# A change to a kernel

A Trainium2 kernel in raw Bass. Each change is traced through the code before it is run; then its result is given, and at the end why.

## The inputs

From the reference program:

~~~python
kernel_name = 'mk_vit_tower_d1_tok_img768_r4_87a2d4'
~~~

The reference program's inputs, by name, type and shape:

~~~text
x: float32 [16, 3, 96, 96]
L0_tok_proj_w: float32 [192, 768]
L0_tok_proj_b: float32 [192]
L0_tok_cls_token: float32 [1, 1, 192]
L0_tok_pos_embedding: float32 [1, 37, 192]
L0_attn_W_qkv: float32 [192, 576]
L0_attn_W_proj: float32 [192, 192]
L0_attn_b_proj: float32 [192]
L0_attn_gamma: float32 [192]
L0_attn_beta: float32 [192]
L0_attn_random_features: float32 [64, 16]
L0_ffn_router_w: float32 [8, 192]
L0_ffn_w1: float32 [8, 192, 768]
L0_ffn_w2: float32 [8, 768, 192]
~~~

## The kernel

This version passes the check below. Parts that the changes do not touch are left out, as marked.

~~~python
from contextlib import ExitStack
import numpy as np
import concourse.bass as bass
from concourse import mybir
from concourse.alu_op_type import AluOpType as ALU
ACT = mybir.ActivationFunctionType
AX = mybir.AxisListType
F32 = mybir.dt.float32
F32R = mybir.dt.float32r
B, C, IMG, PATCH = 16, 3, 96, 16
NP = (IMG // PATCH) ** 2
N = NP + 1
TOK = B * N
HALF = TOK // 2
D = 192
DR = D - 128
KC = PATCH * PATCH * C // 128
T = -(-TOK // 128)
TP = 128 * T
LAST = TOK - 128 * (T - 1)
H, DH, M = 12, 16, 64
PAIRS = H // 2
HG = 4
NG = H // HG
IT = 3
S = -(-B // IT)
VW = DH + 1
E, F = 8, 768
FC = F // 128
WB = 2 * 128 + D
LN_EPS = 1e-5
DEN_EPS = 1e-6
QKV = NG * 128 + D
A_QK, A_V, A_RF, A_MASK = 0, NG * 128, QKV, QKV + HG * M
A_END = A_MASK + 4
B_P, B_R, B_GAM, B_BET, B_TRI = 0, D, D + E, 2 * D + E, 3 * D + E
B_END = B_TRI + E * E
R_QK, R_V, R_P, R_R = 0, NG * 128, NG * 128 + D, NG * 128 + 2 * D
R_END = R_R + E
def vit_tower(nc, xT, embed_w, pos_w, ident_w, att_a, att_b, att_r, expert_w, out):
    ctx = ExitStack()
    with ctx:
        def sb(name, shape, dt=F32):
            return ctx.enter_context(nc.sbuf_tensor(name, shape, dt))
        def psum(name, shape):
            return ctx.enter_context(nc.psum_tensor(name, shape, F32))
        def sem(name):
            return ctx.enter_context(nc.semaphore(name))
        tokP = psum("tokP", [128, 2, 512])
        turnP = psum("turnP", [128, 2, 512])
        featP = psum("featP", [128, 2, 2, 512])
        ident = sb("ident", [128, 128])
        wa = sb("wa", [128, A_END])
        wb = sb("wb", [128, B_END])
        wr = sb("wr", [DR + 1, R_END])
# ... lines 56 to 88 left out
        def early_sb(name, shape, dt=F32):
            return attention.enter_context(nc.sbuf_tensor(name, shape, dt))
        with ExitStack() as embedding:
            x_sb = embedding.enter_context(nc.sbuf_tensor("x_sb", [128, T, KC * 128], F32))
            embed_sb = embedding.enter_context(nc.sbuf_tensor("embed_sb", [128, KC, D], F32))
            pos_sb = embedding.enter_context(nc.sbuf_tensor("pos_sb", [N + 2, D + TP], F32))
        qp = early_sb("qp", [128, PAIRS, TOK])
        qa = early_sb("qa", [128, NG, TOK])
        ka = early_sb("ka", [128, NG, TOK])
# ... lines 98 to 101 left out
        w_in_h = early_sb("w_in_h", [128, 2, QKV], F32R)
        w_in_l = early_sb("w_in_l", [128, 2, QKV], F32R)
# ... lines 104 to 113 left out
        wa_landed = sem("wa_landed")
        wb_landed = sem("wb_landed")
        wr_landed = sem("wr_landed")
# ... lines 117 to 129 left out
        hb_ready = sem("hb_ready")
        xn_ready = sem("xn_ready")
        turned = sem("turned")
        win_high = sem("win_high")
        win_split = sem("win_split")
        xT_high = sem("xT_high")
        xT_split = sem("xT_split")
        x2_ready = sem("x2_ready")
        qk_done = sem("qk_done")
        q_copied = sem("q_copied")
        k_copied = sem("k_copied")
        q_ready = sem("q_ready")
        k_ready = sem("k_ready")
        v_done = sem("v_done")
        vm_ready = sem("vm_ready")
        kproj_done = sem("kproj_done")
        qproj_done = sem("qproj_done")
        kp_ready = sem("kp_ready")
        qp_ready = sem("qp_ready")
        kv_done = sem("kv_done")
        kv_low = sem("kv_low")
        kv_high = sem("kv_high")
        att_done = sem("att_done")
        bank_cleared = sem("bank_cleared")
        nmr_ready = sem("nmr_ready")
        xn2_ready = sem("xn2_ready")
# ... lines 156 to 163 left out
        hid_ready = sem("hid_ready")
        down_done = sem("down_done")
        summed = sem("summed")
        res_ready = sem("res_ready")
        dve_step = sem("dve_step")
        def y_tile(t):
            return featP[:, t // 2, t % 2, 0:D] if t < 4 else tokP[:, 1, 0:D]
        block = ctx.enter_context(nc.Block())
        @block.sync
        def _(sp):
            for half in range(2):
                c, w = KC * 128 // 2, KC * D // 2
                sp.dma_start(embed_sb[:].rearrange("p c d -> p (c d)")[:, w * half:w * (half + 1)],
                             embed_w[:, w * half:w * (half + 1)]).then_inc(embed_landed[half], 16)
                sp.dma_start(x_sb[:, 0, c * half:c * (half + 1)], xT[0][:, c * half:c * (half + 1)]).then_inc(first_landed[half], 16)
            sp.dma_start(pos_sb[:], pos_w).then_inc(pos_landed, 16)
            sp.dma_start(x_sb[:, 1, :], xT[1]).then_inc(x_landed[1], 16)
            sp.dma_start(ident[:], ident_w).then_inc(ident_landed, 16)
            sp.dma_start(x_sb[:, 2, :], xT[2]).then_inc(x_landed[2], 16)
            sp.dma_start(x_sb[:, 3, :], xT[3]).then_inc(x_landed[3], 16)
            sp.dma_start(wr[:], att_r).then_inc(wr_landed, 16)
            sp.dma_start(x_sb[:, 4, :], xT[4]).then_inc(x_landed[4], 16)
            sp.dma_start(wa[:], att_a).then_inc(wa_landed, 16)
            sp.dma_start(wb[:], att_b).then_inc(wb_landed, 16)
            for k in range(2):
                sp.dma_start(w_raw[:, k].rearrange("p c w -> p (c w)"), expert_w[k]).then_inc(w_landed[k], 16)
            def load(k, u):
                sp.wait_ge(w_split, (k - 1) * FC)
                src = expert_w[k] if isinstance(k, int) else expert_w[bass.ds(k, 1)].rearrange("k p w -> (k p) w")
                sp.dma_start(w_raw[:, u].rearrange("p c w -> p (c w)"), src).then_inc(w_landed[u], 16)
            sp.wait_ge(w_split, 2 * FC)
            with sp.Fori(1, E // 2) as i:
                load(i * 2, 0)
                load(i * 2 + 1, 1)
            load(E, 0)
            for t in range(T):
                n = 128 if t < T - 1 else LAST
                sp.wait_ge(res_ready, t + 1)
                sp.dma_start(out[128 * t:128 * t + n, :], res[0:n, t, :]).then_inc(out_stored, 16)
            sp.wait_ge(out_stored, 16 * T)
        @block.gpsimd
        def _(pool):
            nc.gpsimd.memset(mhalf[:], -0.5).then_inc(pool_const, 1)
            nc.gpsimd.memset(kv[:], 0.0).then_inc(pool_const, 1)
            nc.gpsimd.memset(oTa[:, TOK:TP], 0.0).then_inc(pool_const, 1)
            nc.gpsimd.memset(oTb[0:DR, TOK:TP], 0.0).then_inc(pool_const, 1)
            pool.wait_ge(pool_const, 4)
            nc.gpsimd.memset(oTb[DR:DR + 1, :], 1.0).then_inc(pool_const, 1)
            pool.wait_ge(pool_const, 5)
            def inverse_root(norm, t):
                pool.wait_ge(ve_ready[norm], t + 1)
                nc.gpsimd.tensor_tensor(rstd[:, norm, t:t + 1], ve[:, norm, t:t + 1], mhalf[:], ALU.pow).then_inc(rstd_ready[norm], 1)
            for t in range(T):
                inverse_root(0, t)
            pool.wait_ge(wb_landed, 16)
            for t in range(T):
                nc.gpsimd.tensor_tensor(hb[:, t, :], h[:, t, :], wb[:, B_BET:B_BET + D], ALU.add).then_inc(hb_ready, 1)
            for t in range(T + 1):
                if t < T:
                    inverse_root(1, t)
                if t >= 1:
                    inverse_root(2, t - 1)
        @block.scalar
        def _(act):
            for t in range(T + 1):
                if t < T:
                    act.wait_ge(embed_done, t + 1)
                    nc.scalar.copy(h[:, t, :], tokP[:, t % 2, 0:D]).then_inc(h_ready, 1)
                if t >= 1:
                    act.wait_ge(turned, t)
                    c = slice(128 * (t - 1), 128 * t)
                    nc.scalar.copy(xh[:, 0, c], turnP[:, (t - 1) % 2, 0:128]).then_inc(xT_high, 1)
                    nc.scalar.copy(xh[0:DR, 1, c], turnP[0:DR, (t - 1) % 2, 128:256]).then_inc(xT_high, 1)
                if t == 2:
                    act.wait_ge(wr_landed, 16)
                    for at in (0, DR):
                        nc.scalar.copy(w_in_h[at:at + DR, 1, :], wr[0:DR, R_QK:R_QK + QKV]).then_inc(win_high, 1)
                if t == 3:
                    act.wait_ge(wa_landed, 16)
                    nc.scalar.copy(w_in_h[:, 0, :], wa[:, A_QK:A_QK + QKV]).then_inc(win_high, 1)
            for i in range(2 * NG):
                n, g = i // NG, i % NG
                c = slice(HALF * n, HALF * (n + 1))
                act.wait_ge(qk_done, i + 1)
                nc.scalar.copy(ka[0:64, g, c], featP[64:128, (i // 2) % 2, i % 2, 0:HALF]).then_inc(k_copied, 1)
                act.wait_ge(k_copied, i + 1)
                nc.scalar.activation(ka[64:128, g, c], ka[0:64, g, c], ACT.Square).then_inc(k_ready, 1)
            def kv_rows_high(s):
                n = min(IT, B - IT * s)
                act.wait_ge(kv_done, s + 1)
                nc.scalar.activation(
                    kv[64:128, IT * s:IT * s + n, :, VW:2 * VW].rearrange("p i h v -> p h i v"),
                    turnP[64:128].rearrange("p b (h c) -> p (b h) c", c=128)[:, 0:PAIRS, 0:2 * VW * n].rearrange("p h (i v) -> p h i v", i=n)[:, :, :, VW:2 * VW],
                    ACT.Copy, scale=1.0 / M).then_inc(kv_high, 1)
            def high(k, u, j, cols=slice(0, WB)):
                nc.scalar.copy(wh[:, u, j, cols], w_raw[:, u, j, cols]).then_inc(w_high, 1)
            act.wait_ge(pool_const, 5)
            act.wait_ge(w_landed[0], 16)
            act.wait_ge(w_landed[1], 16)
            for s in range(S):
                rows = min(IT, B - IT * s) * N
                act.wait_ge(kproj_done, s + 1)
                if s >= 2:
                    act.wait_ge(kv_done, s - 1)
                nc.scalar.activation(kp[0:rows, s % 2, :], featP[0:rows, 0].rearrange("p b c -> p (b c)")[:, 0:H * M], ACT.Exp).then_inc(kp_ready, 1)
                act.wait_ge(qproj_done, s + 1)
                nc.scalar.activation(qp[:, s, :].rearrange("p (n t) -> p n t", n=2), featP[:, 1, :, 0:HALF], ACT.Exp).then_inc(qp_ready, 1)
                if s >= 1:
                    kv_rows_high(s - 1)
                high(0, 0, s, slice(0, 256))
                high(1, 1, s)
            kv_rows_high(S - 1)
            def take_oT(k):
                act.wait_ge(o_turned, k + 1)
                c = slice(4 * N * k, 4 * N * (k + 1))
                for dst, at, rows in ((oTa, 0, 128), (oTb, 256, DR)):
                    nc.scalar.copy(dst[0:rows, c].rearrange("p (i n) -> p i n", n=N),
                                   turnP[0:rows, k % 2, at:at + 256].rearrange("p (i n) -> p i n", n=64)[:, :, 0:N]).then_inc(oT_ready, 1)
            for k in range(4):
                take_oT(k)
            for t in range(T + 1):
                if t < T:
                    act.wait_ge(nmr_ready, t + 1)
                    nc.scalar.activation(xn2[:, t, 0:D], res[:, t, :], ACT.Identity, bias=nmr[:, t:t + 1],
                                         scale=rstd[:, 2, t:t + 1]).then_inc(xn2_ready, 1)
                    nc.scalar.activation(xn2[:, t, D:256], res[:, t, 128:D], ACT.Identity, bias=nmr[:, t:t + 1],
                                         scale=rstd[:, 2, t:t + 1]).then_inc(xn2_ready, 1)
                if t >= 1:
                    act.wait_ge(turned, T + t)
                    c = slice(128 * (t - 1), 128 * t)
                    src = turnP[:, (t - 1) % 2, 0:256].rearrange("p (h n) -> p h n", h=2)
                    nc.scalar.copy(xh[:, :, c], src).then_inc(x2_high, 1)
                    nc.scalar.copy(x2[:, :, c], src).then_inc(x2_ready, 1)
            act.wait_ge(lg_ready, 1)
            nc.scalar.activation(pe_[:], lg[:], ACT.Exp).then_inc(pexp_ready, 1)
            def gelu(e, u, j, first=False):
                act.wait_ge(up_done, e * FC + j + 1)
                src = featP[:, j % 2, :, 0:HALF]
                nc.scalar.activation(hh[:, u, j, 0:TOK].rearrange("p (n t) -> p n t", n=2), src, ACT.Gelu_apprx_tanh)
                if not (first and j < 2):
                    act.wait_ge(hid_split, e * FC + j - 1)
                nc.scalar.activation(act_full[:, j % 2, :].rearrange("p (n t) -> p n t", n=2), src,
                                     ACT.Gelu_apprx_tanh).then_inc(hid_ready, 1)
            def stage(e, u, first=False):
                act.wait_ge(w_landed[u], (e - u) * 8 + 32)
                act.wait_ge(up_done if first else down_done, FC if first else e * T)
                for j in range(FC):
                    high(e + 2, u, j)
                    gelu(e + 1, 1 - u, j)
# ... lines 313 to 319 left out
        def _(pe):
            def keep_clock(n, bank=0):
                for _ in range(n):
                    pe.matmul(tokP[:, bank, 256:384], spare[:], spare[:], start=True, stop=True)
            pe.wait_ge(spare_ready, 1)
            keep_clock(8)
            def turn(t):
                pe.wait_ge(xn_ready, t + 1)
                if t >= 2:
                    pe.wait_ge(xT_split, 2 * (t - 1))
                pe.transpose(turnP[:, t % 2, 0:128], xn1[:, t, 0:128], ident[:])
                pe.transpose(turnP[0:DR, t % 2, 128:256], xn1[:, t, 128:D], ident[:]).then_inc(turned, 1)
            for t in range(T):
                if t < T:
# ... lines 334 to 342 left out
                    if t == 0:
                        pe.wait_ge(pos_landed, 16)
                    pe.matmul(tokP[:, t % 2, 0:D], pos_sb[:, D + 128 * t:D + 128 * (t + 1)], pos_sb[:, 0:D], start=False, stop=True).then_inc(embed_done, 1)
                if t == 2:
                    pe.wait_ge(ident_landed, 16)
                if t >= 2:
                    turn(t - 2)
            def values(s):
                rows = min(IT, B - IT * s) * N
                c = slice(IT * N * s, IT * N * s + rows)
                v = slice(NG * 128, QKV)
                if s >= 2:
                    pe.wait_ge(vm_ready, s - 1)
                terms = [(xh[:, 0, c], w_in_h[:, 0, v]), (xh[:, 0, c], w_in_l[:, 0, v]), (xl[:, c], w_in_h[:, 0, v]),
                         (xh[:, 1, c], w_in_h[:, 1, v]),
                         (xh[0:DR, 1, c], w_in_l[0:DR, 1, v])]
                for k, (x, weights) in enumerate(terms):
                    mm = pe.matmul(tokP[0:rows, s % 2, 0:D], x, weights, start=(k == 0), stop=(k == len(terms) - 1))
                mm.then_inc(v_done, 1)
            pe.wait_ge(win_split, 2)
            pe.wait_ge(win_high, 3)
            pe.wait_ge(xT_split, 4)
            pe.wait_ge(h_ready, T)
            values(0)
            values(1)
            for i in range(2 * NG):
                n, g = i // NG, i % NG
                if i in (1, 2):
                    turn(T - 3 + i)
                pe.wait_ge(xT_split, 2 * (3 if n == 0 else T))
                if i >= 4:
                    pe.wait_ge(q_copied, i - 3)
                    pe.wait_ge(k_copied, i - 3)
                c = slice(HALF * n, HALF * (n + 1))
                bank = featP[:, (i // 2) % 2, i % 2, 0:HALF]
                w = slice(128 * g, 128 * (g + 1))
                terms = [(w_in_h[:, 0, w], xh[:, 0, c]), (w_in_h[:, 0, w], xl[:, c]), (w_in_l[:, 0, w], xh[:, 0, c]),
                         (w_in_h[:, 1, w], xh[:, 1, c]), (w_in_l[0:DR, 1, w], xh[0:DR, 1, c])]
                for k, (weights, x) in enumerate(terms):
                    mm = pe.matmul(bank, weights, x, start=(k == 0), stop=(k == len(terms) - 1))
                mm.then_inc(qk_done, 1)
            def key_sums(s):
                n = min(IT, B - IT * s)
                pe.wait_ge(kp_ready, s + 1)
                pe.wait_ge(vm_ready, s + 1)
                if s >= 1:
                    pe.wait_ge(kv_low, s)
                    pe.wait_ge(kv_high, s)
                for p in range(PAIRS):
                    mm = pe.matmul(turnP[:, p // 4, 128 * (p % 4):128 * (p % 4) + 2 * VW * n].rearrange("p (i v) -> p i v", i=n),
                                   kp[0:n * N, s % 2, 128 * p:128 * (p + 1)],
                                   vm[0:n * N, s % 2, 0:n, 2 * p:2 * p + 2, :].rearrange("p i h v -> p i (h v)"), start=True, stop=True)
                mm.then_inc(kv_done, 1)
            for s in range(S):
                rows = min(IT, B - IT * s) * N
                c = slice(IT * N * s, IT * N * s + rows)
                if s == 0:
                    pe.wait_ge(k_ready, 2 * NG)
                    pe.wait_ge(q_ready, 2 * NG)
                else:
                    pe.wait_ge(kp_ready, s)
                for g in range(NG):
                    mm = pe.matmul(featP[0:rows, 0, g // 2, 256 * (g % 2):256 * (g % 2) + HG * M], ka[:, g, c], wa[:, A_RF:A_RF + HG * M], start=True, stop=True)
                mm.then_inc(kproj_done, 1)
                if s >= 1:
                    pe.wait_ge(qp_ready, s)
                for n in range(2):
                    mm = pe.matmul(featP[:, 1, n, 0:HALF], wa[:, A_RF + 128 * (s % 2):A_RF + 128 * (s % 2 + 1)],
                                   qa[:, s // 2, HALF * n:HALF * (n + 1)], start=True, stop=True)
                mm.then_inc(qproj_done, 1)
                if s >= 1:
                    key_sums(s - 1)
                if s + 2 < S:
                    values(s + 2)
            key_sums(S - 1)
            pe.wait_ge(qp_ready, S)
            pe.wait_ge(kv_low, S)
            pe.wait_ge(kv_high, S)
            pe.wait_ge(bank_cleared, 1)
            def router(t):
                pe.wait_ge(x2_ready, t + 1)
                c = slice(128 * t, 128 * (t + 1))
                logits = tokP[:, 0, E * t:E * (t + 1)]
                pe.matmul(logits, x2[:, 0, c], wb[:, B_R:B_R + E], start=True, stop=False)
                pe.matmul(logits, x2[0:DR, 1, c], wr[0:DR, R_R:R_R + E], start=False, stop=True).then_inc(router_done, 1)
            def project(t):
                if t == 0:
                    pe.wait_ge(wb_landed, 16)
                if t == T - 1:
                    pe.wait_ge(vm_ready, S)
                pe.wait_ge(oT_ready, 2 * (-(-min(128 * (t + 1), TOK) // (4 * N))))
                c = slice(128 * t, 128 * (t + 1))
                y = y_tile(t)
                pe.matmul(y, ident[:], xn1[:, t, :], start=True, stop=False)
                pe.matmul(y, oTa[:, c], wb[:, B_P:B_P + D], start=False, stop=False)
                pe.matmul(y, oTb[:, c], wr[:, R_P:R_P + D], start=False, stop=True).then_inc(y_done, 1)
            def turn_o(k):
                pe.wait_ge(o_ready, k + 1)
                if k >= 2:
                    pe.wait_ge(oT_ready, 2 * (k - 1))
                for gg in range(2):
                    f = o[:, k, H * gg:H * (gg + 1), :].rearrange("p h d -> p (h d)")
                    pe.transpose(turnP[:, k % 2, 128 * gg:128 * (gg + 1)], f[:, 0:128], ident[:])
                    mm = pe.transpose(turnP[0:DR, k % 2, 256 + 128 * gg:256 + 128 * (gg + 1)], f[:, 128:D], ident[:])
                mm.then_inc(o_turned, 1)
            for k in range(4):
                for gg in range(2):
                    for half in range(2):
                        b = 4 * k + 2 * gg + half
                        for p in range(PAIRS):
                            at = 2 * VW * (PAIRS * gg + p)
                            mm = pe.matmul(featP[64 * half:64 * half + N, k // 2, k % 2, at:at + 2 * VW],
                                           qp[:, p, N * b:N * (b + 1)], kv[:, b, p, :], start=True, stop=True)
                mm.then_inc(att_done, 1)
                if k >= 1:
                    turn_o(k - 1)
                if k >= 2:
                    project(k - 2)
            turn_o(3)
            for t in range(2, T):
                project(t)
# ... lines 464 to 473 left out
            def up(e, u, j, first=False, halves=(0, 1)):
                pe.wait_ge(w_split, 2 * j + 1 if first else e * FC + j + 1)
                if not (first and j < 2):
                    pe.wait_ge(hid_ready, e * FC + j - 1)
                a, b = slice(0, 128), slice(128, 256)
                terms = [(wh[:, u, j, a], xh[:, 0]), (wh[:, u, j, a], xl[:]), (wl[:, u, j, a], xh[:, 0]),
                         (wh[:, u, j, b], xh[:, 1]),
# ... lines 481 to 485 left out
                if 1 in halves:
                    mm.then_inc(up_done, 1)
            def down(e, u, t, first=False):
                if t == 0:
# ... lines 490 to 500 left out
                for j in range(FC):
                    pe.matmul(tokP[0:n, bank, 0:2 * D].rearrange("p (k d) -> p k d", k=2), hh[:, u, j, c], whl[:, 1 - u, j, :, w],
                              start=(j == 0), stop=(j == FC - 1), skip_group_check=True)
                    mm = pe.matmul(tokP[0:n, bank, 0:D], hl[:, u, j, c], wh[:, 1 - u, j, w], start=False, stop=(j == FC - 1), skip_group_check=True)
                mm.then_inc(down_done, 1)
            def stage(e, u, first=False):
                for j in range(FC):
                    up(e + 1, 1 - u, j)
                    if j >= 1:
                        down(e, u, j - 1, first)
# ... lines 511 to 526 left out
        def _(dve):
            steps = [0]
            def mark(ins):
                steps[0] += 1
                ins.then_inc(dve_step, 1)
                return steps[0]
            def link(ins):
                dve.wait_ge(dve_step, mark(ins))
            def moments(norm, t, src):
                link(nc.vector.bn_stats(stat[:, norm, t, :], src))
                link(nc.vector.bn_aggr(mv[:, norm, t, :], stat[:, norm, t, :]))
                add_eps(norm, t)
            def add_eps(norm, t):
                nc.vector.tensor_scalar(ve[:, norm, t:t + 1], mv[:, norm, t, 1:2], LN_EPS, None, ALU.add).then_inc(ve_ready[norm], 1)
            def normalise(norm, t, src, dst):
                dve.wait_ge(rstd_ready[norm], t + 1)
                nc.vector.tensor_scalar(dst[:, t, :], src[:, t, :], mv[:, norm, t, 0:1], rstd[:, norm, t:t + 1],
                                        ALU.subtract, ALU.mult).then_inc(xn_ready, 1)
            nc.vector.memset(spare[:], 0.0).then_inc(spare_ready, 1)
            nc.vector.memset(featP[:, :, :, HALF:2 * H * VW], 0.0).then_inc(bank_cleared, 1)
            for t in range(T + 2):
                if t < T:
                    dve.wait_ge(h_ready, t + 1)
                    moments(0, t, h[:, t, :])
                if 1 <= t <= T:
                    normalise(0, t - 1, h, xn1)
                if t >= 2:
                    c = slice(128 * (t - 2), 128 * (t - 1))
                    dve.wait_ge(xT_high, 2 * (t - 1))
                    nc.vector.tensor_tensor(xl[:, c], turnP[:, t % 2, 0:128], xh[:, 0, c].bitcast(F32), ALU.subtract).then_inc(xT_split, 1)
                    nc.vector.tensor_tensor(xh[DR:128, 1, c], turnP[0:DR, t % 2, 128:256], xh[0:DR, 1, c].bitcast(F32),
                                            ALU.subtract).then_inc(xT_split, 1)
                if t == 2:
                    dve.wait_ge(win_high, 1)
                    nc.vector.tensor_tensor(w_in_l[0:DR, 1, :], wr[0:DR, R_QK:R_QK + QKV], w_in_h[0:DR, 1, :].bitcast(F32),
                                            ALU.subtract).then_inc(win_split, 1)
                if t == 3:
                    dve.wait_ge(win_high, 3)
                    nc.vector.tensor_tensor(w_in_l[:, 0, :], wa[:, A_QK:A_QK + QKV], w_in_h[:, 0, :].bitcast(F32),
                                            ALU.subtract).then_inc(win_split, 1)
                if t == 4:
                    for u in range(2):
                        nc.vector.tensor_copy(vm[:, u, :, :, DH:VW].rearrange("p i h v -> p i (h v)"),
                                              wa[0:IT * N, A_MASK:A_MASK + IT].unsqueeze(2).broadcast_to([IT * N, IT, H]))
            for i in range(2 * NG):
                n, g = i // NG, i % NG
                c = slice(HALF * n, HALF * (n + 1))
                dve.wait_ge(qk_done, i + 1)
                nc.vector.tensor_copy(qa[0:64, g, c], featP[0:64, (i // 2) % 2, i % 2, 0:HALF]).then_inc(q_copied, 1)
                dve.wait_ge(q_copied, i + 1)
                nc.vector.tensor_tensor(qa[64:128, g, c], qa[0:64, g, c], qa[0:64, g, c], ALU.mult).then_inc(q_ready, 1)
            def mask_values(s):
                n = min(IT, B - IT * s)
                rows = n * N
                dve.wait_ge(v_done, s + 1)
                if s >= 2:
                    dve.wait_ge(kv_done, s - 1)
                nc.vector.tensor_tensor(
                    vm[0:rows, s % 2, 0:n, :, 0:DH],
                    tokP[0:rows, s % 2, 0:D].rearrange("p (h d) -> p h d", d=DH).unsqueeze(1).broadcast_to([rows, n, H, DH]),
                    wa[0:rows, A_MASK:A_MASK + n].unsqueeze(2).unsqueeze(3).broadcast_to([rows, n, H, DH]),
                    ALU.mult).then_inc(vm_ready, 1)
            def kv_rows_low(s):
                n = min(IT, B - IT * s)
                dve.wait_ge(kv_done, s + 1)
                nc.vector.tensor_scalar(
                    kv[0:64, IT * s:IT * s + n, :, 0:VW].rearrange("p i h v -> p h i v"),
                    turnP[0:64].rearrange("p b (h c) -> p (b h) c", c=128)[:, 0:PAIRS, 0:2 * VW * n].rearrange("p h (i v) -> p h i v", i=n)[:, :, :, 0:VW],
                    1.0 / M, None, ALU.mult).then_inc(kv_low, 1)
            def low(k, u, j, cols=slice(0, WB)):
                dve.wait_ge(w_high, 2 * j + k + 1 if isinstance(k, int) and k < 2 else k * FC + j + 1)
                nc.vector.tensor_tensor(wl[:, u, j, cols], w_raw[:, u, j, cols], wh[:, u, j, cols].bitcast(F32), ALU.subtract).then_inc(w_split, 1)
            dve.wait_ge(pool_const, 5)
            for s in range(S):
                mask_values(s)
                if s >= 1:
                    kv_rows_low(s - 1)
                    low(0, 0, s - 1, slice(0, 256))
                    low(1, 1, s - 1)
            kv_rows_low(S - 1)
            low(0, 0, S - 1, slice(0, 256))
            low(1, 1, S - 1)
            for k in range(4):
                dve.wait_ge(att_done, k + 1)
                both = featP[:, k // 2, k % 2, 0:2 * H * VW].rearrange("p (h v) -> p h v", v=VW)
                link(nc.vector.tensor_scalar(den[:, k, :].unsqueeze(2), both[:, :, DH:VW], DEN_EPS, None, ALU.add))
                link(nc.vector.reciprocal(rden[:, k, :], den[:, k, :]))
                nc.vector.tensor_tensor(o[:, k], both[:, :, 0:DH], rden[:, k, :].unsqueeze(2).broadcast_to([128, 2 * H, DH]),
                                        ALU.mult).then_inc(o_ready, 1)
            dve.wait_ge(wb_landed, 16)
            dve.wait_ge(hb_ready, T)
            def x2_low(t):
                c = slice(128 * t, 128 * (t + 1))
                dve.wait_ge(x2_ready, t + 1)
                nc.vector.tensor_tensor(xl[:, c], x2[:, 0, c], xh[:, 0, c].bitcast(F32), ALU.subtract)
                nc.vector.tensor_tensor(xh[64:128, 1, c], x2[64:128, 1, c], xh[64:128, 1, c].bitcast(F32), ALU.subtract).then_inc(x2_split, 1)
            mark_of = {}
            def need(*what):
                dve.wait_ge(dve_step, mark_of[what])
            for t in range(T + 4):
                a, b, c, d = t, t - 1, t - 2, t - 4
                if a < T:
                    dve.wait_ge(y_done, a + 1)
                    mark_of["stats1", a] = mark(nc.vector.bn_stats(stat[:, 1, a, :], y_tile(a)))
                if 0 <= b < T:
                    dve.wait_ge(rstd_ready[1], b + 1)
                    mark_of["affine", b] = mark(nc.vector.scalar_tensor_tensor(
                        out=res[:, b, :], in0=y_tile(b), scalar=mv[:, 1, b, 0:1], in1=wb[:, B_GAM:B_GAM + D], op0=ALU.subtract, op1=ALU.mult))
                if a < T:
                    need("stats1", a)
# ... lines 637 to 644 left out
                if 0 <= c < T:
                    dve.wait_ge(rstd_ready[2], c + 1)
                    nc.vector.scalar_tensor_tensor(out=nmr[:, c:c + 1], in0=mv[:, 2, c, 0:1], scalar=-1.0, in1=rstd[:, 2, c:c + 1],
                                                   op0=ALU.mult, op1=ALU.mult).then_inc(nmr_ready, 1)
                if 0 <= b < T:
                    need("residual", b)
# ... lines 651 to 658 left out
            def hidden_low(e, u, j):
                dve.wait_ge(hid_ready, e * FC + j + 1)
                nc.vector.tensor_tensor(hl[:, u, j, 0:TOK], act_full[:, j % 2, :], hh[:, u, j, 0:TOK].bitcast(F32), ALU.subtract).then_inc(hid_split, 1)
            dve.wait_ge(router_done, T)
            logits = tokP[:, 0, 0:T * E].rearrange("p (t e) -> p t e", e=E)
            link(nc.vector.tensor_reduce(lmax[:].unsqueeze(2), logits, AX.X, ALU.max))
            nc.vector.tensor_tensor(lg[:], logits, lmax[:].unsqueeze(2).broadcast_to([128, T, E]), ALU.subtract).then_inc(lg_ready, 1)
            hidden_low(0, 0, 0)
            dve.wait_ge(pexp_ready, 1)
            link(nc.vector.tensor_reduce(psumr[:].unsqueeze(2), pe_[:], AX.X, ALU.add))
            link(nc.vector.reciprocal(prec[:], psumr[:]))
# ... lines 670 to 684 left out
            def add_expert(e, u, t, first=False):
                bank = (u * T + t) % 2
                dve.wait_ge(down_done, e * T + t + 1)
                n = 128 if t < T - 1 else LAST
                g = gate[0:n, t, e:e + 1] if isinstance(e, int) else gate[0:n, t, bass.ds(e, 1)]
# ... lines 690 to 697 left out
            def stage(e, u, first=False):
                for j in range(FC):
                    low(e + 2, u, j)
                    hidden_low(e + 1, 1 - u, j)
                    if j >= 1:
                        if j == 1 and not first:
                            dve.wait_ge(summed, e * T)
                        add_expert(e, u, j - 1, first)
            stage(0, 0, True)
            with dve.Fori(1, E // 2) as i:
                stage(i * 2 - 1, 1)
                stage(i * 2, 0)
            dve.wait_ge(summed, (E - 1) * T)
            for t in range(T):
                add_expert(E - 1, 1, t)
                dve.wait_ge(summed, (E - 1) * T + t + 1)
                n = 128 if t < T - 1 else LAST
                nc.vector.tensor_tensor(res[0:n, t, :], res[0:n, t, :], res_low[0:n, t, :], ALU.add).then_inc(res_ready, 1)
def kernel(x, L0_tok_proj_w, L0_tok_proj_b, L0_tok_cls_token, L0_tok_pos_embedding, L0_attn_W_qkv, L0_attn_W_proj,
# ... lines 717 to 720 left out
    def rows(a, n):
        return np.concatenate([a, np.zeros((n - a.shape[0], a.shape[1]), f32)])
# ... lines 723 to 749 left out
    att_a = np.concatenate([w_qk[:128], w_v[:128], rf, image], axis=1)
    att_b = np.concatenate([w_p[:128], w_r[:128], *wide], axis=1)
    att_r = np.concatenate([rows(w_qk[128:], DR + 1), rows(w_v[128:], DR + 1),
                            np.concatenate([w_p[128:], np.asarray(L0_attn_b_proj)[None]]), rows(w_r[128:], DR + 1)], axis=1)
# ... lines 754 to 763 left out
    for name, a in (("xT", xT), ("embed_w", embed_w), ("pos_w", pos_w), ("ident_w", np.eye(128, dtype=f32)), ("att_a", att_a),
                    ("att_b", att_b), ("att_r", att_r), ("expert_w", expert_w)):
        arrays[name] = np.ascontiguousarray(a)
        args.append(nc.dram_tensor(name, a.shape, F32, kind="ExternalInput").ap())
    args.append(nc.dram_tensor("out", (TOK, D), F32, kind="ExternalOutput").ap())
# ... lines 769 to 772 left out
~~~

## The check

Each version is built for the chip and then run in the instruction-level simulator with its race detector on. The run must end, and the outputs must be finite and agree with the reference within bounds. A version can fail by a data race, a semaphore race, a deadlock, NaN or inf, wrong values, a read of memory that it has not written, or a refusal by the build. The simulator fills memory that was never written with NaN and refuses most reads of bytes that still belong to an earlier tile.

## Change 1, to the kernel above

~~~diff
--- before.py
+++ after.py
@@ -137,7 +137,6 @@
         x2_ready = sem("x2_ready")
         qk_done = sem("qk_done")
         q_copied = sem("q_copied")
-        k_copied = sem("k_copied")
         q_ready = sem("q_ready")
         k_ready = sem("k_ready")
         v_done = sem("v_done")
@@ -167,7 +166,7 @@
         res_ready = sem("res_ready")
         dve_step = sem("dve_step")
         def y_tile(t):
-            return featP[:, t // 2, t % 2, 0:D] if t < 4 else tokP[:, 1, 0:D]
+            return featP[:, 1 - t // 2, t % 2, 0:D] if t < 4 else tokP[:, 1, 0:D]
         block = ctx.enter_context(nc.Block())
         @block.sync
         def _(sp):
@@ -178,12 +177,12 @@
                 sp.dma_start(x_sb[:, 0, c * half:c * (half + 1)], xT[0][:, c * half:c * (half + 1)]).then_inc(first_landed[half], 16)
             sp.dma_start(pos_sb[:], pos_w).then_inc(pos_landed, 16)
             sp.dma_start(x_sb[:, 1, :], xT[1]).then_inc(x_landed[1], 16)
+            sp.dma_start(wr[:], att_r).then_inc(wr_landed, 16)
+            sp.dma_start(wa[:], att_a).then_inc(wa_landed, 16)
             sp.dma_start(ident[:], ident_w).then_inc(ident_landed, 16)
             sp.dma_start(x_sb[:, 2, :], xT[2]).then_inc(x_landed[2], 16)
             sp.dma_start(x_sb[:, 3, :], xT[3]).then_inc(x_landed[3], 16)
-            sp.dma_start(wr[:], att_r).then_inc(wr_landed, 16)
             sp.dma_start(x_sb[:, 4, :], xT[4]).then_inc(x_landed[4], 16)
-            sp.dma_start(wa[:], att_a).then_inc(wa_landed, 16)
             sp.dma_start(wb[:], att_b).then_inc(wb_landed, 16)
             for k in range(2):
                 sp.dma_start(w_raw[:, k].rearrange("p c w -> p (c w)"), expert_w[k]).then_inc(w_landed[k], 16)
@@ -215,6 +214,11 @@
                 nc.gpsimd.tensor_tensor(rstd[:, norm, t:t + 1], ve[:, norm, t:t + 1], mhalf[:], ALU.pow).then_inc(rstd_ready[norm], 1)
             for t in range(T):
                 inverse_root(0, t)
+            for i in range(2 * NG):
+                n, g = i // NG, i % NG
+                c = slice(HALF * n, HALF * (n + 1))
+                pool.wait_ge(q_copied, i + 1)
+                nc.gpsimd.tensor_tensor(qa[64:128, g, c], qa[0:64, g, c], qa[0:64, g, c], ALU.mult).then_inc(q_ready, 1)
             pool.wait_ge(wb_landed, 16)
             for t in range(T):
                 nc.gpsimd.tensor_tensor(hb[:, t, :], h[:, t, :], wb[:, B_BET:B_BET + D], ALU.add).then_inc(hb_ready, 1)
@@ -225,29 +229,27 @@
                     inverse_root(2, t - 1)
         @block.scalar
         def _(act):
+            act.wait_ge(wr_landed, 16)
+            for at in (0, DR):
+                nc.scalar.copy(w_in_h[at:at + DR, 1, :], wr[0:DR, R_QK:R_QK + QKV]).then_inc(win_high, 1)
             for t in range(T + 1):
                 if t < T:
                     act.wait_ge(embed_done, t + 1)
                     nc.scalar.copy(h[:, t, :], tokP[:, t % 2, 0:D]).then_inc(h_ready, 1)
+                if t == 0:
+                    act.wait_ge(wa_landed, 16)
+                    nc.scalar.copy(w_in_h[:, 0, :], wa[:, A_QK:A_QK + QKV]).then_inc(win_high, 1)
                 if t >= 1:
                     act.wait_ge(turned, t)
                     c = slice(128 * (t - 1), 128 * t)
                     nc.scalar.copy(xh[:, 0, c], turnP[:, (t - 1) % 2, 0:128]).then_inc(xT_high, 1)
                     nc.scalar.copy(xh[0:DR, 1, c], turnP[0:DR, (t - 1) % 2, 128:256]).then_inc(xT_high, 1)
-                if t == 2:
-                    act.wait_ge(wr_landed, 16)
-                    for at in (0, DR):
-                        nc.scalar.copy(w_in_h[at:at + DR, 1, :], wr[0:DR, R_QK:R_QK + QKV]).then_inc(win_high, 1)
-                if t == 3:
-                    act.wait_ge(wa_landed, 16)
-                    nc.scalar.copy(w_in_h[:, 0, :], wa[:, A_QK:A_QK + QKV]).then_inc(win_high, 1)
             for i in range(2 * NG):
                 n, g = i // NG, i % NG
                 c = slice(HALF * n, HALF * (n + 1))
                 act.wait_ge(qk_done, i + 1)
-                nc.scalar.copy(ka[0:64, g, c], featP[64:128, (i // 2) % 2, i % 2, 0:HALF]).then_inc(k_copied, 1)
-                act.wait_ge(k_copied, i + 1)
-                nc.scalar.activation(ka[64:128, g, c], ka[0:64, g, c], ACT.Square).then_inc(k_ready, 1)
+                nc.scalar.copy(ka[0:64, g, c], featP[64:128, (i // 2) % 2, i % 2, 0:HALF])
+                nc.scalar.activation(ka[64:128, g, c], featP[64:128, (i // 2) % 2, i % 2, 0:HALF], ACT.Square).then_inc(k_ready, 1)
             def kv_rows_high(s):
                 n = min(IT, B - IT * s)
                 act.wait_ge(kv_done, s + 1)
@@ -257,17 +259,21 @@
                     ACT.Copy, scale=1.0 / M).then_inc(kv_high, 1)
             def high(k, u, j, cols=slice(0, WB)):
                 nc.scalar.copy(wh[:, u, j, cols], w_raw[:, u, j, cols]).then_inc(w_high, 1)
+            def query_exp(s):
+                act.wait_ge(qproj_done, s + 1)
+                nc.scalar.activation(qp[:, s, :].rearrange("p (n t) -> p n t", n=2), featP[:, 1, :, 0:HALF], ACT.Exp).then_inc(qp_ready, 1)
             act.wait_ge(pool_const, 5)
             act.wait_ge(w_landed[0], 16)
             act.wait_ge(w_landed[1], 16)
+            query_exp(0)
             for s in range(S):
                 rows = min(IT, B - IT * s) * N
                 act.wait_ge(kproj_done, s + 1)
                 if s >= 2:
                     act.wait_ge(kv_done, s - 1)
                 nc.scalar.activation(kp[0:rows, s % 2, :], featP[0:rows, 0].rearrange("p b c -> p (b c)")[:, 0:H * M], ACT.Exp).then_inc(kp_ready, 1)
-                act.wait_ge(qproj_done, s + 1)
-                nc.scalar.activation(qp[:, s, :].rearrange("p (n t) -> p n t", n=2), featP[:, 1, :, 0:HALF], ACT.Exp).then_inc(qp_ready, 1)
+                if s + 1 < PAIRS:
+                    query_exp(s + 1)
                 if s >= 1:
                     kv_rows_high(s - 1)
                 high(0, 0, s, slice(0, 256))
@@ -372,7 +378,7 @@
                 pe.wait_ge(xT_split, 2 * (3 if n == 0 else T))
                 if i >= 4:
                     pe.wait_ge(q_copied, i - 3)
-                    pe.wait_ge(k_copied, i - 3)
+                    pe.wait_ge(k_ready, i - 3)
                 c = slice(HALF * n, HALF * (n + 1))
                 bank = featP[:, (i // 2) % 2, i % 2, 0:HALF]
                 w = slice(128 * g, 128 * (g + 1))
@@ -393,32 +399,35 @@
                                    kp[0:n * N, s % 2, 128 * p:128 * (p + 1)],
                                    vm[0:n * N, s % 2, 0:n, 2 * p:2 * p + 2, :].rearrange("p i h v -> p i (h v)"), start=True, stop=True)
                 mm.then_inc(kv_done, 1)
+            def query_features(s):
+                g = s // 2
+                pe.wait_ge(q_ready, NG + g + 1)
+                if s == 0:
+                    pe.wait_ge(k_ready, 4)
+                else:
+                    pe.wait_ge(qp_ready, s)
+                for n in range(2):
+                    mm = pe.matmul(featP[:, 1, n, 0:HALF], wa[:, A_RF + 128 * (s % 2):A_RF + 128 * (s % 2 + 1)],
+                                   qa[:, g, HALF * n:HALF * (n + 1)], start=True, stop=True)
+                mm.then_inc(qproj_done, 1)
+            query_features(0)
             for s in range(S):
                 rows = min(IT, B - IT * s) * N
                 c = slice(IT * N * s, IT * N * s + rows)
                 if s == 0:
                     pe.wait_ge(k_ready, 2 * NG)
-                    pe.wait_ge(q_ready, 2 * NG)
+                    pe.wait_ge(q_copied, 2 * NG)
                 else:
                     pe.wait_ge(kp_ready, s)
                 for g in range(NG):
                     mm = pe.matmul(featP[0:rows, 0, g // 2, 256 * (g % 2):256 * (g % 2) + HG * M], ka[:, g, c], wa[:, A_RF:A_RF + HG * M], start=True, stop=True)
                 mm.then_inc(kproj_done, 1)
-                if s >= 1:
-                    pe.wait_ge(qp_ready, s)
-                for n in range(2):
-                    mm = pe.matmul(featP[:, 1, n, 0:HALF], wa[:, A_RF + 128 * (s % 2):A_RF + 128 * (s % 2 + 1)],
-                                   qa[:, s // 2, HALF * n:HALF * (n + 1)], start=True, stop=True)
-                mm.then_inc(qproj_done, 1)
+                if s + 1 < PAIRS:
+                    query_features(s + 1)
                 if s >= 1:
                     key_sums(s - 1)
                 if s + 2 < S:
                     values(s + 2)
-            key_sums(S - 1)
-            pe.wait_ge(qp_ready, S)
-            pe.wait_ge(kv_low, S)
-            pe.wait_ge(kv_high, S)
-            pe.wait_ge(bank_cleared, 1)
             def router(t):
                 pe.wait_ge(x2_ready, t + 1)
                 c = slice(128 * t, 128 * (t + 1))
@@ -437,6 +446,9 @@
                 pe.matmul(y, oTa[:, c], wb[:, B_P:B_P + D], start=False, stop=False)
                 pe.matmul(y, oTb[:, c], wr[:, R_P:R_P + D], start=False, stop=True).then_inc(y_done, 1)
             def turn_o(k):
+                if k == 0:
+                    pe.wait_ge(kv_low, S)
+                    pe.wait_ge(kv_high, S)
                 pe.wait_ge(o_ready, k + 1)
                 if k >= 2:
                     pe.wait_ge(oT_ready, 2 * (k - 1))
@@ -445,15 +457,22 @@
                     pe.transpose(turnP[:, k % 2, 128 * gg:128 * (gg + 1)], f[:, 0:128], ident[:])
                     mm = pe.transpose(turnP[0:DR, k % 2, 256 + 128 * gg:256 + 128 * (gg + 1)], f[:, 128:D], ident[:])
                 mm.then_inc(o_turned, 1)
+            pe.wait_ge(qp_ready, PAIRS)
+            pe.wait_ge(bank_cleared, 1)
             for k in range(4):
+                tiles = -(-min(4 * (k + 1), B) // IT)
+                pe.wait_ge(kv_low, tiles)
+                pe.wait_ge(kv_high, tiles)
                 for gg in range(2):
                     for half in range(2):
                         b = 4 * k + 2 * gg + half
                         for p in range(PAIRS):
                             at = 2 * VW * (PAIRS * gg + p)
-                            mm = pe.matmul(featP[64 * half:64 * half + N, k // 2, k % 2, at:at + 2 * VW],
+                            mm = pe.matmul(featP[64 * half:64 * half + N, 1 - k // 2, k % 2, at:at + 2 * VW],
                                            qp[:, p, N * b:N * (b + 1)], kv[:, b, p, :], start=True, stop=True)
                 mm.then_inc(att_done, 1)
+                if k == 0:
+                    key_sums(S - 1)
                 if k >= 1:
                     turn_o(k - 1)
                 if k >= 2:
@@ -544,10 +563,17 @@
                                         ALU.subtract, ALU.mult).then_inc(xn_ready, 1)
             nc.vector.memset(spare[:], 0.0).then_inc(spare_ready, 1)
             nc.vector.memset(featP[:, :, :, HALF:2 * H * VW], 0.0).then_inc(bank_cleared, 1)
+            dve.wait_ge(win_high, 1)
+            nc.vector.tensor_tensor(w_in_l[0:DR, 1, :], wr[0:DR, R_QK:R_QK + QKV], w_in_h[0:DR, 1, :].bitcast(F32),
+                                    ALU.subtract).then_inc(win_split, 1)
             for t in range(T + 2):
                 if t < T:
                     dve.wait_ge(h_ready, t + 1)
                     moments(0, t, h[:, t, :])
+                if t == 1:
+                    dve.wait_ge(win_high, 3)
+                    nc.vector.tensor_tensor(w_in_l[:, 0, :], wa[:, A_QK:A_QK + QKV], w_in_h[:, 0, :].bitcast(F32),
+                                            ALU.subtract).then_inc(win_split, 1)
                 if 1 <= t <= T:
                     normalise(0, t - 1, h, xn1)
                 if t >= 2:
@@ -556,14 +582,6 @@
                     nc.vector.tensor_tensor(xl[:, c], turnP[:, t % 2, 0:128], xh[:, 0, c].bitcast(F32), ALU.subtract).then_inc(xT_split, 1)
                     nc.vector.tensor_tensor(xh[DR:128, 1, c], turnP[0:DR, t % 2, 128:256], xh[0:DR, 1, c].bitcast(F32),
                                             ALU.subtract).then_inc(xT_split, 1)
-                if t == 2:
-                    dve.wait_ge(win_high, 1)
-                    nc.vector.tensor_tensor(w_in_l[0:DR, 1, :], wr[0:DR, R_QK:R_QK + QKV], w_in_h[0:DR, 1, :].bitcast(F32),
-                                            ALU.subtract).then_inc(win_split, 1)
-                if t == 3:
-                    dve.wait_ge(win_high, 3)
-                    nc.vector.tensor_tensor(w_in_l[:, 0, :], wa[:, A_QK:A_QK + QKV], w_in_h[:, 0, :].bitcast(F32),
-                                            ALU.subtract).then_inc(win_split, 1)
                 if t == 4:
                     for u in range(2):
                         nc.vector.tensor_copy(vm[:, u, :, :, DH:VW].rearrange("p i h v -> p i (h v)"),
@@ -573,8 +591,6 @@
                 c = slice(HALF * n, HALF * (n + 1))
                 dve.wait_ge(qk_done, i + 1)
                 nc.vector.tensor_copy(qa[0:64, g, c], featP[0:64, (i // 2) % 2, i % 2, 0:HALF]).then_inc(q_copied, 1)
-                dve.wait_ge(q_copied, i + 1)
-                nc.vector.tensor_tensor(qa[64:128, g, c], qa[0:64, g, c], qa[0:64, g, c], ALU.mult).then_inc(q_ready, 1)
             def mask_values(s):
                 n = min(IT, B - IT * s)
                 rows = n * N
@@ -608,7 +624,7 @@
             low(1, 1, S - 1)
             for k in range(4):
                 dve.wait_ge(att_done, k + 1)
-                both = featP[:, k // 2, k % 2, 0:2 * H * VW].rearrange("p (h v) -> p h v", v=VW)
+                both = featP[:, 1 - k // 2, k % 2, 0:2 * H * VW].rearrange("p (h v) -> p h v", v=VW)
                 link(nc.vector.tensor_scalar(den[:, k, :].unsqueeze(2), both[:, :, DH:VW], DEN_EPS, None, ALU.add))
                 link(nc.vector.reciprocal(rden[:, k, :], den[:, k, :]))
                 nc.vector.tensor_tensor(o[:, k], both[:, :, 0:DH], rden[:, k, :].unsqueeze(2).broadcast_to([128, 2 * H, DH]),
~~~

### Trace

1. Hunks in order.
- `k_copied` is removed.
- `y_tile` uses `featP[:, 1 - t // 2, ...]`.
- The DMAs of `wr` and `wa` move earlier.
- Pool takes over the squaring of `qa` (`q_copied`, `q_ready`).
- ACT: the `w_in_h` copies move earlier (`win_high`); the `ka` copy loses its increment; Square now reads `featP` directly.
- ACT: `query_exp` runs one step ahead.
- PE: the bank-reuse wait becomes `k_ready`; `query_features` runs one step ahead.
- PE: `key_sums(S - 1)` moves after attention group k=0; the `kv_low`/`kv_high` waits become per group; attention banks swap to `1 - k // 2`.
- DVE: the `w_in_l` splits move earlier; the squaring is removed; `both` swaps banks.

Constants: N=37, TOK=592, HALF=296, T=5, NG=3, PAIRS=6, S=6, VW=17, DR=64.

2. Early weight split. Does `w_in_h` share bytes with `x_sb`, since the early tensors follow the closed `embedding` stack? `qp`, `qa`, `ka` (6+3+3)·592·4 = 28416 B come first, plus unprinted tensors. The embedding stack holds 15360+4608+3328 = 23296 B, which is smaller, so with allocation in code order `w_in_h` lies beyond it. `win_high` order is still at=0, at=DR, then `wa`, so DVE's waits on 1 and 3 keep their meaning. Is there a cycle? ACT waits only on DMAs first; DVE's wait for `win_high` 3 at t=1 needs ACT's t=0, which needs `embed_done` 1 from PE. PE's first `turn` comes at t=2. Nothing loops.

3. QK loop banks, `featP[:, (i//2)%2, i%2]`: i=0 (0,0), 1 (0,1), 2 (1,0), 3 (1,1), 4 (0,0), 5 (0,1). Reuse at i=4 waits `q_copied` 1 and `k_ready` 1. ACT's two reads of trip 0 are the unmarked copy and then Square with `k_ready`. The Trainium skill, "PSUM — Partial Sum Buffer", gives the ScalarE queue as strict FIFO and engine-attached increments as firing on completion. The copy precedes the marked instruction on that queue, so `k_ready` stands for both `ka` halves; the page does not spell out completion order for ScalarE, which leaves a small doubt. DVE reads partitions 0-63 and ACT 64-127: different quadrants, no collision.

4. Pool squaring. Trip i waits `q_copied` i+1, reads `qa[0:64]` and writes `qa[64:128]`; all SBUF, both inputs start at partition 0. No Pool trip reads another's output. Aliasing with `x_sb`: `q_copied` follows `qk_done`, after all embedding matmuls. Whether GpSimd accepts an output on other partitions than its inputs, the Trainium skill does not say; it describes each core as serving its own 16 partitions, so a refusal is a modest risk. Pool's later `hb` adds read `h`; `inverse_root(0,4)` already follows `h_ready` 5 through DVE.

5. `query_features(0)` writes (1,0),(1,1). Last readers: trips 2 and 3. ACT's are covered by `k_ready` 4; DVE's by `q_ready` 4, since Pool trip 3 waited `q_copied` 4. It reads `qa` group g from trips g and 3+g: `q_ready` ≥ NG+g+1 gives 4, 4, 5, 5, 6, 6. For s≥1, `qp_ready` s frees the banks. The key projection at s=0 writes (0,0),(0,1) after `k_ready` 6 and `q_copied` 6. These waits are sufficient.

6. Order in the s loop. PE: Q0, K0, Q1, V2, K1, Q2, KS0, V3, ..., K5, KS4. ACT: q0, kp0, q1, high, kp1, q2, kvh0, ..., kp5, kvh4, high, kvh5. ACT's kp s waits `kv_done` s-1, meaning KS(s-2), issued in PE's trip s-1. V2 waits `vm_ready` 1 from `mask_values(0)`. DVE's `low(0,0,0)` waits `w_high` 1 from ACT's trip 0. `mask_values(5)` waits `kv_done` 4 and `v_done` 6, both issued by trip 4 and trip 3. Every wait is met.

7. Attention k=0: tiles = ceil(4/3) = 2; k=1: 3; k=2: 4; k=3: ceil(16/3) = 6. Images 0-3 lie in tiles 0-1, 4-7 in 1-2, 8-11 in 2-3, 12-15 in 4-5, so `kv` reads are covered. k=0 writes (1,0) after `qp_ready` 6, which covers ACT's last read of `featP[:, 1]`. KS5 follows and waits `kp_ready` 6, so k=2 and k=3 on (0,0),(0,1) come after the last `kp` Exp. DVE waits `att_done` 1 only after `kv_rows_low(5)`, which needs KS5; PE issues KS5 before `turn_o(0)` waits `o_ready` 1. `turn_o(0)` waits `kv_low`/`kv_high` 6 before overwriting `turnP`. No deadlock, no race here.

8. `y_tile` banks: t=0 (1,0), 1 (1,1), 2 (0,0), 3 (0,1): the same bank as attention group t. `project(0)` follows `turn_o(1)`, which waited `o_ready` 2; `project(1)` follows `o_ready` 3; `project(2..)` follows `turn_o(3)` and `o_ready` 4. The mapping stays consistent.

9. Unwritten rows. `both` reads all 128 partitions, columns 0:408, while attention writes only rows 0:37 and 64:101. Rows 37-63 and 101-127 come from earlier writes: columns 0:296 from QK trips on all 128 partitions in all four banks, columns 296:408 from the `bank_cleared` memset. Later, key projections overwrite rows 0:111 of (0,0) columns 0:512 and (0,1) columns 0:256; query features overwrite 0:296 of (1,*). All are written, finite values. The swap exchanges which group sees which leftovers; the set of four banks read is unchanged. `den` on those rows adds 1e-6 to projection values; in columns ≥296 the value is 0, giving 1e6 times finite data. `take_oT` keeps only `0:N` of each 64. The leftovers are the same bytes as before: last query feature s=5, last key tiles. No new inf arises.

10. `add_expert`, `down` and `kernel` are partly left out, as are lines 464-473 and 637-658; any direct bank index there is unseen.

11. A PE write against DVE's memset of `featP` columns 296:408: with the split moved, QK matmuls still follow `xT_split`, issued by DVE after the memset. `vm` ones column at t=4 reads `wa` after DVE's `win_high` 3 wait, which follows `wa_landed`. On DVE the removed `q_copied` self-wait went only with the squaring, and `mask_values(0)` touches nothing in `qa`.

12. Weighing. No certain fault is found. The riskiest new accesses are PE's read of `ka[0:64]` and reuse of its bank, resting on `k_ready` from the following Square, closed by `pe.wait_ge(k_ready, 2 * NG)` and `pe.wait_ge(k_ready, i - 3)`; next is attention k=2 into (0,0), closed by `pe.wait_ge(kp_ready, s + 1)` in `key_sums(5)`. Residual risks are a race report on the unmarked copy and a refusal of the partition-shifted Pool output. The forecast is a pass.

Verdict before the run: it passes the check (chance of passing: 70 in 100).

### Result

The version failed with a data race.

~~~text
RaceCondition: Serialization hazard (Pool instruction with Q7 core 0 writing SBUF partitions 64-79 then Pool instruction with Q7 core 4 writing SBUF partitions 64-79): the earlier instruction is Pool instruction #21 and engine Pool is only synchronized with Pool instructions through #15 when the current instruction issues; two Q7 cores both reading, or both writing, the same 16 SBUF partitions at the same time can corrupt data and hang the Pool engine (seen on trn2 hardware). Make the Pool engine wait for the earlier instruction's completion before it issues the current one.
Earlier instruction:
I-140 :  PL TensorTensor wait:S[q_copied]>=6 out=[dt.float32@qa_set+115144:[[1776, 64], [1, 296]]] in=[dt.float32@qa_set+1480:[[1776, 64], [1, 296]], dt.float32@qa_set+1480:[[1776, 64], [1, 296]]] op=AluOpType.mult  update:S[q_ready]++1
Current instruction:
I-142 :  PL TensorTensor wait:S[wb_landed]>=16 out=[dt.float32@hb_set:[[960, 128], [1, 192]]] in=[dt.float32@h_set:[[960, 128], [1, 192]], dt.float32@wb_set+392:[[648, 128], [1, 192]]] op=AluOpType.add  update:S[hb_ready]++1
~~~

## Trying a fix

The message names the last squaring, `q_copied>=6`, as Pool #21, and the first `hb` add as current, with Pool known complete only through #15. Q7 cores count from the operand's start partition. The squaring writes `qa[64:128]`, so core 0 writes partitions 64-79; the `hb` add starts at 0, so core 4 writes 64-79. Change 1 moved the squarings to Pool. Between them and the adds stands only `pool.wait_ge(wb_landed, 16)`, a DMA's count that says nothing of a squaring. A repair must make Pool wait for all six squarings, `q_ready` at 2 * NG. One wait before the adds also covers every later full-height Pool instruction. Before the squarings, `q_copied` follows DVE's waits on `rstd_ready[0]`; the memset at partition DR has `pool_const` waits on both sides. No other place needs a wait.

~~~diff
--- before.py
+++ after.py
@@ -220,4 +220,5 @@
                 pool.wait_ge(q_copied, i + 1)
                 nc.gpsimd.tensor_tensor(qa[64:128, g, c], qa[0:64, g, c], qa[0:64, g, c], ALU.mult).then_inc(q_ready, 1)
+            pool.wait_ge(q_ready, 2 * NG)
             pool.wait_ge(wb_landed, 16)
             for t in range(T):
~~~

Only the six squarings raise `q_ready`, so its count of 6 proves them all complete before the first `hb` add. They need only `q_copied`, which DVE raises before it waits for `hb_ready`, so the new wait closes no cycle. Nothing is allocated or renumbered. What remains is a fault that the stop hid in the reordered attention groups, the swapped banks or the left-out lines; their printed waits look sufficient, so a pass is likely. Chance of passing: 87 in 100.

The patched version passed the check.

The pass confirms that waiting for all six squarings cures the fault; the patched version was not run on a chip. The added order is what is needed, since the sixth squaring must be complete before the first `hb` add. Pool gives up the overlap of the last squarings with the start of the adds, and the squaring stays on Pool. The reordered attention and the swapped banks passed only together, so neither is proven alone.

## Why change 1 failed

The deciding rule comes from the message: two Q7 cores must not both write, or both read, the same 16 SBUF partitions at once, even in different tensors. The Trainium skill, "GPSIMD Engine Reference", agrees that consecutive Pool instructions are no barrier between cores. Before the change DVE did the squaring, and the `hb` adds followed `inverse_root`, likely with each core on its own partitions in both.

The trace in hindsight. Step 4 went wrong. It said "No Pool trip reads another's output" and treated the shifted output only as "a refusal is a modest risk"; the build accepted it. Its premise that each core serves its own fixed 16 partitions is false here, since the count begins at the operand's start partition. For the next instruction it said "Pool's later `hb` adds read `h`" and checked only that data dependence. It never asked which core touches partitions 64-127 in the last squaring and in the first add.

The printed code held a sign: the only other Pool write starting at partition 64, `memset(oTb[DR:DR + 1, :], 1.0)`, stands between `pool.wait_ge(pool_const, 4)` and `pool.wait_ge(pool_const, 5)`. In the failing version the squaring loop ends with no such wait.

Step 12 therefore ranked the wrong accesses as riskiest. The unmarked `ka` copy doubted in step 3 is also in the patched version, which passed; that settles nothing about the chip. Step 9 also erred, without bearing on the failure: "in columns ≥296 the value is 0" is false in bank (0,0), where the key projections wrote columns 256:512 on rows 0:111 after the memset. The counts in steps 2, 5, 6 and 7 hold on recount.

To carry over. When a change adds or moves a GpSimd compute instruction, or removes a wait beside one, compare its operands' start partitions with those of its Pool neighbours, reads with reads and writes with writes, by core and partition and not only by tensor. Where a different core would read, or write, the same 16 partitions as in an earlier instruction, check that some wait proves the earlier instruction complete before Pool issues the later one.
